# A change to a kernel

A Trainium2 kernel in Tile. Each change is traced through the code before it is run; then its result is given, and at the end why.

## The inputs

From the reference program:

~~~python
kernel_name = 'mk_xattn_seq_d1_seqx_r4_c0a098'
~~~

The reference program's inputs, by name, type and shape:

~~~text
x: float32 [2, 1024, 256]
ctx_768: float32 [2, 154, 192]
L0_xattn_ln1_g: float32 [256]
L0_xattn_ln1_b: float32 [256]
L0_xattn_ln2_g: float32 [256]
L0_xattn_ln2_b: float32 [256]
L0_xattn_ln3_g: float32 [256]
L0_xattn_ln3_b: float32 [256]
L0_xattn_sa_wq: float32 [256, 1024]
L0_xattn_sa_wk: float32 [256, 1024]
L0_xattn_sa_wv: float32 [256, 1024]
L0_xattn_sa_wo: float32 [1024, 256]
L0_xattn_sa_bo: float32 [256]
L0_xattn_ca_wq: float32 [256, 1024]
L0_xattn_ca_wk: float32 [192, 1024]
L0_xattn_ca_wv: float32 [192, 1024]
L0_xattn_ca_wo: float32 [1024, 256]
L0_xattn_ca_bo: float32 [256]
L0_xattn_ff_w1: float32 [256, 2048]
L0_xattn_ff_b1: float32 [2048]
L0_xattn_ff_w2: float32 [1024, 256]
L0_xattn_ff_b2: float32 [256]
~~~

## The kernel

This version passes the check below. Parts that the changes do not touch are left out, as marked.

~~~python
from contextlib import ExitStack
import concourse.bass as bass
import concourse.tile as tile
from concourse import mybir
from concourse.masks import make_identity
from concourse._compat import with_exitstack
F32 = mybir.dt.float32
AF = mybir.ActivationFunctionType
ALU = mybir.AluOpType
AX = mybir.AxisListType
P = 128
EPS = 1e-5
@with_exitstack
def tile_transformer_block(ctx: ExitStack, tc: tile.TileContext, a: dict, out: bass.AP):
# ... lines 15 to 17 left out
    B, S, D = x.shape
    T, DC = cond.shape[1:]
    DA = w["sa_wq"].shape[1]
    DF = w["ff_w2"].shape[0]
    DH = 64
    NPAIR = DA // (2 * DH)
    NQ = 4
    HP = NPAIR // NQ
    NT = S // P
    GT = 4
    NG = NT // GT
    NC = D // P
    HR = P // 2
    NH = D // HR
    CC = DC // 2
    KP = T // 2
    KB = 32
    NB = -(-T // KB)
    VC = 2 * P
    HB = 512
    QG = 2 * KB
    TP = NB * KB
    NM = P // QG
    QH = S // 2
    GH = QH // QG
    NK = HB // KB
    TG = HB // T
    NF = DF // P
    SH = GH // 2
# ... lines 47 to 49 left out
    const = ctx.enter_context(tc.tile_pool(name="const", bufs=1))
    one = ctx.enter_context(tc.tile_pool(name="one", bufs=1))
    wpool = ctx.enter_context(tc.tile_pool(name="w", bufs=1))
    p2 = ctx.enter_context(tc.tile_pool(name="p2", bufs=2))
    small = ctx.enter_context(tc.tile_pool(name="small", bufs=4))
    pt_ = ctx.enter_context(tc.tile_pool(name="pt", bufs=2))
    pp_ = ctx.enter_context(tc.tile_pool(name="pp", bufs=7))
    ps_m = ctx.enter_context(tc.tile_pool(name="ps_m", bufs=2, space=bass.MemoryType.PSUM))
    ps_o = ctx.enter_context(tc.tile_pool(name="ps_o", bufs=2, space=bass.MemoryType.PSUM))
    dram = ctx.enter_context(tc.tile_pool(name="dram", bufs=1, space=bass.MemoryType.DRAM))
    scored = ExitStack()
    ps_s = scored.enter_context(tc.tile_pool(name="ps_s", bufs=2, space=bass.MemoryType.PSUM))
    def mm_tile(name):
        return ps_m.tile([P, HB], F32, tag="mm", name=name)
    def sum_tile(name):
        return ps_o.tile([P, HB], F32, tag="po", name=name)
    xt = {
        (b, g): const.tile([P, GT, D], F32, tag=f"x{b}{g}", name=f"x{b}{g}")
        for b in range(B) for g in range(NG)
    }
    def load_x(queue, b, t):
        queue.dma_start(
            out=xt[b, t // GT][:, t % GT:t % GT + 2, :],
# ... lines 73 to 76 left out
    n_of = {n: w[n].shape[0] // (HR if n in twice else P) for n in names}
    n_rows = sum(n_of.values())
    cols = const.tile([P, n_rows], F32, tag="cols", name="cols")
# ... lines 80 to 86 left out
    rows = pp_.tile([n_rows - n_cols, P], F32, tag="P", name="rows")
    for t in range(0, NT // 2, 2):
        load_x(nc.sync, 0, t)
        load_x(nc.scalar, 0, NT // 2 + t)
    for n in names[:2]:
        for r0 in range(0, P, HR):
            (nc.scalar if n == names[0] else nc.sync).dma_start(
                out=cols[r0:r0 + HR, row_of[n]:row_of[n] + NH],
                in_=w[n].rearrange("(r p) -> p r", p=HR),
            )
    bias = {}
    def load_bias(n):
        bias[n] = one.tile([P, D], F32, tag="bias", name=n)
        nc.sync.dma_start(out=bias[n], in_=w[n].partition_broadcast(P))
    def load_rows(pool, tag, name, src, p, queue=nc.sync):
        c = src.shape[0] // p
        t = pool.tile([p, c, src.shape[1]], F32, tag=tag, name=name)
        queue.dma_start(out=t, in_=src.rearrange("(c p) f -> p c f", p=p))
        return t
    def load_slice(name, c0, n, p):
# ... lines 107 to 112 stand in the diff
            nc.sync.dma_start(out=t[r0:r0 + HR], in_=own.rearrange("(c p) f -> p c f", p=HR))
# ... lines 114 to 120 stand in the diff
    def load_ahead_parts():
        def tile_of_x(t):
            nc.sync.dma_start(
                out=xt[B - 1, t // GT][:, t % GT, :], in_=x[B - 1, t * P:(t + 1) * P, :])
        tiles = [lambda t=t: tile_of_x(t) for t in tile_order("sa")]
        slots = [u * 2 * SH + n for u in range(1, 3) for n in (0, 1, 4, 5)]
        return dict(zip(slots, tiles))
    def load_out(kind, b, g):
        t = wo[kind, b, g] = p2.tile([P, HP, D], F32, tag="wo", name=f"{kind}_wo{b}_{g}")
# ... lines 130 to 137 stand in the diff
        for f in range(0, P, p):
            nc.sync.dma_start(out=own[:, f:f + p], in_=w[n].rearrange("(r p) -> r p", p=p))
    cn = []
    for b in range(B):
        cn.append(pp_.tile([KP, 2, DC], F32, tag="P", name=f"cn{b}"))
        nc.sync.dma_start(out=cn[b], in_=cond[b].rearrange("(t p) d -> p t d", p=KP))
    load_bias("sa_bo")
    power = const.tile([P, 2], F32, tag="power", name="power")
    nc.gpsimd.memset(power, -0.5)
    ident = const.tile([P, P], F32, tag="ident", name="ident")
# ... lines 148 to 154 stand in the diff
    def turn_rows():
        pt = spare["bank"]("p_rows")
        nc.tensor.transpose(
            pt[:, :n_rows - n_cols], rows, ident[:n_rows - n_cols, :n_rows - n_cols]
        )
        return lambda: nc.scalar.copy(cols[:, n_cols:], pt[:, :n_rows - n_cols])
    def turn_context(b):
        pc = spare["bank"](f"pc{b}")
        for c in range(2):
            for i in range(2):
                nc.tensor.transpose(
                    pc[:CC, c * T + i * KP:c * T + (i + 1) * KP],
                    cn[b][:, i, c * CC:(c + 1) * CC], ident[:KP, :KP],
                )
        return lambda: nc.scalar.copy(
            ctxT[:, :, b * TP:b * TP + T], pc[:CC, :2 * T].rearrange("p (c k) -> p c k", c=2)
        )
    ends = const.tile([P, DA // 2], F32, tag="ends", name="ends")
    hT, vs, qk, oT = {}, {}, {}, {}
    spare = {"bank": mm_tile, "out": mm_tile, "turned": False}
    added = set()
    def norm_pieces(kind, b, first=False):
        ln = {"sa": "ln1", "ca": "ln2", "ff": "ln3"}[kind]
        g0, b0 = row_of[ln + "_g"], row_of[ln + "_b"]
        st = {}
        nh = NC if kind == "ff" else NH
# ... lines 181 to 188 stand in the diff
            nc.vector.bn_stats(s6, xt[b, order[t] // GT][:, order[t] % GT, :])
            nc.vector.bn_aggr(st["mv", t // 2 * 2][:, t % 2, :], s6)
        def deviation(t):
            mv = st["mv", t]
            var = small.tile([P, 2], F32, tag="var", name=f"var_{ln}_{b}_{t}")
            (nc.vector if first else nc.gpsimd).tensor_scalar(
                var, mv[:, :, 1], EPS, 1.0, op0=ALU.add, op1=ALU.mult
            )
            rstd = small.tile([P, 2], F32, tag="rstd", name=f"rstd_{ln}_{b}_{t}")
            nc.gpsimd.tensor_tensor(rstd, var, power, ALU.pow)
            st["rstd", t] = rstd
        def normalize(t):
            rstd = st["rstd", t]
            off = small.tile([P, 2], F32, tag="off", name=f"off_{ln}_{b}_{t}")
            nc.vector.scalar_tensor_tensor(
                off, st["mv", t][:, :, 0], -1.0, rstd, op0=ALU.mult, op1=ALU.mult
            )
            pool, tag = (one, "xn") if narrow(kind, b) and not first else (pp_, "P")
            xn = pool.tile([P, nh, 2, D // nh], F32, tag=tag, name=f"xn_{ln}_{b}_{t}")
            st["xn", t] = xn
            for i in range(2):
                xs = xt[b, order[t + i] // GT][:, order[t + i] % GT, :]
                xs, own = xs.rearrange("p (c d) -> p c d", c=nh), xn[:, :, i, :]
                if (kind, b) == ("ff", B - 1):
                    soon.append(lambda own=own, xs=xs, i=i: nc.scalar.activation(
                        own, xs, AF.Identity, bias=off[:, i:i + 1], scale=rstd[:, i:i + 1]))
                elif not narrow(kind, b) or first and i == 1:
# ... lines 216 to 220 left out
        def turn(t):
            n = 2 if first else 1
            bank = mm_tile if first and t == 2 else spare["bank"]
            ph = [bank(f"ph_{ln}_{b}_{t}_{i}") for i in range(n)]
            for i in range(2 * D // P):
                nc.tensor.transpose(
                    ph[i * n * P // (2 * D)][:, i % (2 * D // P // n) * P:][:, :P],
                    st["xn", t].rearrange("p c i d -> p (c i d)")[:, i * P:(i + 1) * P], ident)
            def store():
                k = NC * 2 * P // nh
                for c in range(nh):
                    own = st["hT"][:, c, t // 2 * k:(t // 2 + 1) * k]
                    turned = ph[c * n // nh][:, c % (nh // n) * k:][:, :k]
# ... lines 234 to 256 left out
        later.extend(lambda t=t: add(t) for t in range(NT))
        if b == B - 1 and kind != "ff":
            later.append(lambda: load_bias({"sa": "ca_bo", "ca": "ff_b2"}[kind]))
    def norm_beside(kind, b):
        after = {"sa": None, "ca": "sa", "ff": "ca"}[kind]
# ... lines 262 to 264 left out
        for fns, first in ((turn, 3), (stats, 0), (deviation, 1), (normalize, 2)):
            for i, fn in enumerate(fns):
                t = i if fns is stats else 2 * i + 1
                lag.setdefault(first + t // n, []).append((fn, fns is turn))
        for k in range(NT // n + 3):
            tiles = tile_order(kind)[k * n:(k + 1) * n]
            needs = [(after, b, half, t) for half in range(NQ) for t in tiles if after]
            def step(fns):
                done = [fn() for fn, _ in fns]
                return next((fn for fn in done if fn), None)
            parts = [lag[k]]
            if kind == "ca" and b == B - 1 or kind == "ff" and b < B - 1:
                parts = [[f for f in lag[k] if f[1] == turns] for turns in (True, False)]
            for fns in parts:
                if fns:
                    side.append(
                        (any(turns for _, turns in fns), needs, lambda fns=fns: step(fns)))
        if not narrow(kind, b):
            side.append((False, (), lambda: add_biases(kind, b)))
    def two_banks(name):
        return [mm_tile(f"{name}_{r}") for r in range(2)]
    def project_both(pq, wt, h, m, t0=0, n=S // 2, at=0):
        for c in range(NH):
            for f in range(0, P, m):
                for r in range(2):
                    own = slice(r * HR, (r + 1) * HR)
                    nc.tensor.matmul(
                        pq[r][f:f + m, at:at + n], lhsT=wt[own, c, f:f + m],
                        rhs=h[own, c, t0:t0 + n], start=(c == 0), stop=(c == NH - 1),
                        tile_position=(r * HR, f),
                    )
    def take_both(dst, pq, mul=None, t0=0, n=S // 2, shared=False):
        for r in range(2):
            k0, own = r * S // 2 + t0, pq[r][:, :n]
            if mul is not None:
                if shared and r:
                    nc.vector.tensor_scalar(
                        dst[:, k0:k0 + n], own, mul, 1.0, op0=ALU.mult, op1=ALU.mult)
                else:
                    nc.scalar.activation(dst[:, k0:k0 + n], own, AF.Copy, scale=mul)
                continue
            dk = dst.rearrange("p (h n j) -> p n h j", h=2, j=KB)[:, k0 // QG:(k0 + n) // QG]
            own = own.rearrange("p (n h j) -> p n h j", h=2, j=KB)
            if shared and r:
# ... lines 309 to 341 stand in the diff
    def self_unit(b, pr):
# ... lines 343 to 349 stand in the diff
        project_both(pq, wsl["sa", pr, "q"], hT["sa", b], m, t0, S // 2 - t0)
        return lambda: take_both(qk["sa", b, pr][0], pq, scale, t0, S // 2 - t0)
    def self_pieces(b, pr):
        def q():
# ... lines 354 to 371 stand in the diff
        for e in range(2):
            for i in range(HP):
                nc.tensor.matmul(
                    py[:, e * D:(e + 1) * D], lhsT=o[:, i, (t + e) * P:(t + e + 1) * P],
                    rhs=wo[kind, b, g][:, i, :], start=(i == 0), stop=(i == HP - 1),
                )
        xs = xt[b, t // GT][:, t % GT:t % GT + 2, :].rearrange("p t d -> p (t d)")
        def add():
# ... lines 380 to 383 left out
    def out_rounds(b, g, tiles):
        o = oT["sa", b, g]
        py = [bank(f"pr{b}_{g}_{t}") for bank, t in zip([sum_tile] * 2 + [mm_tile] * 2, tiles)]
        def cross(pair, swapped):
            for i in range(HP):
                for f in range(0, P, KB):
                    for r in (1, 0):
                        at = 2 * pair + (r ^ swapped)
                        own, t0 = slice(r * HR, (r + 1) * HR), tiles[at] * P + f
                        nc.tensor.matmul(
                            py[at][f:f + KB, :D], lhsT=o[own, i, t0:t0 + KB],
                            rhs=wo["sa", b, g][own, i, :],
                            start=swapped == 0 and i == 0, stop=swapped == 1 and i == HP - 1,
                            tile_position=(r * HR, f), skip_group_check=True)
        def second(pair):
            seen = small.tile([1, 1], F32, tag="seen", name=f"seen{b}_{g}_{tiles[2 * pair]}", bufs=1)
            nc.scalar.copy(seen, py[2 * pair][:1, :1])
            cross(pair, 1)
        def add(at):
            t = tiles[at]
            xs = xt[b, t // GT][:, t % GT, :]
            nc.vector.tensor_tensor(xs, py[at][:, :D], xs, ALU.add)
            added.add(("sa", b, g, t))
        for pair in range(2):
            cross(pair, 0)
        return [lambda pair=pair: second(pair) for pair in range(2)], [
            lambda at=at: add(at) for at in range(4)]
    def out_order(kind):
        return [t for t in tile_order("ff" if kind == "ca" else "ca") if t % 2 == 0]
    def scores(u, q, k, g):
        sc = ps_s.tile([P, 2, HB], F32, tag="s", name=f"s_{u}")
        for a4 in range(4):
            a2, h = divmod(a4, 2)
            for j in range(2):
                r = slice(j * DH, (j + 1) * DH)
                c = g * QG + a2 * KB
                nc.tensor.matmul(
                    sc[a4 * KB:(a4 + 1) * KB, j, :], lhsT=q[r, c:c + KB],
                    rhs=k[r, h * HB:(h + 1) * HB], start=True, stop=True,
                    tile_position=(j * DH, a4 * KB),
# ... lines 424 to 427 left out
    def exponents(u, sc, st, i, between=()):
        pr = pp_.tile([P, 2, HB], F32, tag="P", name=f"p_{u}")
# ... lines 430 to 437 left out
    def exchange(st, last=False):
# ... lines 439 to 449 left out
    def denominators(u, st, dd):
# ... lines 451 to 453 left out
        nc.gpsimd.tensor_tensor(zz, ee, st[:, :, 1].rearrange("p s i j -> p s (i j)"), ALU.mult)
# ... lines 455 to 457 left out
    def weigh(po, v, pT, t):
        for e in range(2):
            for a2 in range(2):
                r = slice(a2 * QG, (a2 + 1) * QG)
                n = 2 * t + (e ^ a2)
                for d in range(0, 2 * DH, KB):
                    nc.tensor.matmul(
                        po[a2][d:d + KB, :QH // 2],
                        lhsT=v[r, t, e, d:d + KB], rhs=pT[r, d // DH * NK + n, :],
                        start=(t == 0 and e == 0), stop=(t == NT - 1 and e == 1),
                        tile_position=(a2 * QG, d),
                    )
    work, outs = [], []
    side, lates = [], []
    stores, adds = [], []
    later, soon = [], []
    def run(piece):
        done = piece()
        if done is not None:
            (adds if getattr(done, "adds", False) else stores).append(done)
    def flush(queue):
        for fn in queue:
            fn()
        queue.clear()
    def run_work(n, n_side, bank=None, n_sum=0):
        while n > 0 and work:
            n -= work[0].banks
            run(work.pop(0))
        for _ in range(min(n_side, len(side))):
            needs_bank, needs, fn = side[0]
            if needs_bank and not bank and n <= 0 or not added.issuperset(needs):
                break
            if needs_bank and not bank:
                n -= 1
            spare["bank"] = bank or mm_tile
            run(fn)
            side.pop(0)
        for i in range(min(max(n, 0) + n_sum, len(outs))):
            spare["out"] = mm_tile if i < n else sum_tile
            run(outs.pop(0))
    def out_pieces(kind, b, half, tiles):
# ... lines 499 to 504 stand in the diff
        v = slot[p]
        v["rd"] = small.tile([P, 4], F32, tag="rd", name=f"rd_{p}")
        nc.vector.reciprocal(v["rd"], v["den"])
    def weighted(p, i, js=(0, 1)):
        v = slot[p]
        pr = v["members"][i]
        for j in js:
# ... lines 512 to 522 left out
        pr = v["members"][i]
# ... lines 524 to 526 left out
    def turn_group(p, i):
        if p < 0:
            return
        h, g = divmod(p, SH)
        if g == 0 and i == 0:
            halves[h] = pt_.tile([P, 2 * NK, QH // 2], F32, tag="pT", name=f"pT_{h}")
        c = (2 * g + i) * KB
        nc.vector.transpose(
            halves[h][:, :, c:c + KB],
# ... lines 536 to 539 left out
    def softmax_steps(p):
        before, older = slot.get(p - 1), slot.get(p - 2)
# ... lines 542 to 544 left out
        if before:
            before["dd"] = differences(p - 1, before["st"])
    def softmax_join(p):
        if p in slot:
            v = slot[p]
            v["ee"], v["den"] = denominators(p, v["st"], v["dd"])
    def self_values(h, part):
        b, pr = units[h // 2]
        if part == 0:
            halves[h, "po"] = [sum_tile(f"po_{h}_{a2}") for a2 in range(2)]
            if pr % HP == 0 and h % 2 == 0:
# ... lines 556 to 562 stand in the diff
        def store():
            for a2 in range(2):
                nc.scalar.copy(
                    dst.rearrange("p (g a i) -> p g a i", a=2, i=KB)[:, :, a2, :],
                    po[a2][:, :QH // 2].rearrange("p (g i) -> p g i", i=KB),
                )
        return store
# ... lines 570 to 576 stand in the diff
        if p >= 2:
            reciprocals(p - 2)
        maxima(sc[1], st, 1)
        def then(between, taken):
            members = [exponents(f"{p}_0", sc[0], st, 0, between[:1])]
            for fn in between[1:]:
                fn()
            softmax_steps(p)
            members.append(exponents(f"{p}_1", sc[1], st, 1))
# ... lines 586 to 588 left out
            exchange(st, p == SA - 1)
            slot[p] = {"st": st, "members": members}
            turn_group(p - 3, 1)
            for fn in taken:
                fn()
            if p >= 2:
                turn_group(p - 2, 0)
        return then
    held, kept, rounds = [], [], []
# ... lines 598 to 631 stand in the diff
    CG = [(t, min(TG, NT - t)) for t in range(0, NT, TG)]
    CA = len(CG) * NU
    crossed, pTc = {}, {}
    def cross_queries(b, pr, m=P, bank=mm_tile, tag="QT"):
        q = qk["ca", b, pr] = p2.tile([P, S], F32, tag=tag, name=f"q_ca{b}_{pr}")
        pq = [bank(f"pq_ca{b}_{pr}_{r}") for r in range(2)]
        project_both(pq, wsl["ca", pr, "q"], hT["ca", b], m)
        return lambda: take_both(q, pq, scale)
    def load_keys(pr, n):
        t = load_rows(wpool, "ck", f"ca_wk_{pr}", w["ca_wk"][:, pr * P:(pr + n) * P], CC)
        for i in range(n):
            wsl["ca", pr + i, "k"] = t[:, :, i * P:(i + 1) * P]
    def context_keys(pr, bank):
        pk = bank(f"pk_{pr}")
        for c in range(2):
            nc.tensor.matmul(
# ... lines 648 to 654 stand in the diff
        for c in range(2):
            nc.sync.dma_start(out=t[:, c], in_=own[:, c])
        wsl["ends"] = t
    vd = {
        (b, pr): dram.tile([TP, VC], F32, name=f"vd{b}_{pr}")
# ... lines 660 to 666 stand in the diff
                    r0 = (2 * b + half) * KB
                    nc.tensor.matmul(
                        pe[r0:r0 + KB, :], lhsT=ctxT[:, c, (b + 1) * TP - KB:(b + 1) * TP],
                        rhs=wsl["ends"][:, c, half, :], start=(c == 0), stop=(c == 1),
                        tile_position=(0, r0),
                    )
        def keep(b, pr):
            half, c0 = divmod(pr * P, DA // 2)
            last = (2 * b + half) * KB
            nc.sync.dma_start(out=vd[b, pr][P:, :], in_=ends[last:last + KB, c0:c0 + VC])
        def store():
            nc.scalar.copy(ends, pe)
            later.extend(
                lambda b=b, pr=pr: [keep(b, pr), keep(b, pr + 2)]
                for b in range(B) for pr in range(0, NPAIR, 4))
        return store
    def context_values(b, pr, bank=mm_tile):
        v = vs["ca", b, pr // 2] = pt_.tile([P, NB, VC], F32, tag="V", name=f"v_ca{b}_{pr}")
        pv = bank(f"pv_ca{b}_{pr}")
        for c in range(2):
            nc.tensor.matmul(
                pv[:, :VC], lhsT=ctxT[:, c, b * TP:b * TP + P],
                rhs=wsl["ca", pr, "v"][:, c, :], start=(c == 0), stop=(c == 1),
            )
        def store():
            own = one.tile([P, VC], F32, tag="own_v", name=f"own_v{b}_{pr}")
            nc.scalar.copy(own, pv[:, :VC])
            later.insert(0, lambda: nc.sync.dma_start(out=vd[b, pr][:P, :], in_=own))
# ... lines 695 to 699 left out
            later.insert(2, lambda: back(0))
            later.insert(3, lambda: back(2))
        return store
    def cross_pieces(b, pr):
        return [
            costing(2, lambda: cross_queries(b, pr, KB)),
            costing(2, lambda: cross_queries(*units[1], KB, tag="KT")),
        ]
    def cross_first(c):
# ... lines 709 to 715 stand in the diff
                r = slice(j * DH, (j + 1) * DH)
                nc.tensor.matmul(
                    sc[:, j, i * T:(i + 1) * T], lhsT=q[r, (t0 + i) * P:(t0 + i + 1) * P],
                    rhs=k[r, :], start=True, stop=True,
                )
        neg = small.tile([P, 2, 4], F32, tag="zz", name=f"neg_{c}")
        nc.vector.tensor_reduce(
            neg[:, :, :nt], sc[:, :, :nt * T].rearrange("p j (i k) -> p j i k", k=T), AX.X, ALU.max,
            negate=True,
        )
        def then(between=None):
            pr_ = pp_.tile([P, 2, TG, NB * KB], F32, tag="P", name=f"p_{c}")
            nc.gpsimd.memset(pr_[:, :, :, T:], 0.0)
            den = small.tile([P, 2, TG], F32, tag="den", name=f"den_{c}")
            for j in range(2):
                if j and between:
                    between()
                for i in range(nt):
                    nc.scalar.activation(
                        pr_[:, j, i, :T], sc[:, j, i * T:(i + 1) * T], AF.Exp,
                        bias=neg[:, j, i:i + 1], accum_out=den[:, j, i:i + 1],
                    )
            def late():
                rden = small.tile([P, 2, TG], F32, tag="rden", name=f"rden_{c}")
                nc.vector.reciprocal(rden[:, :, :nt], den[:, :, :nt])
                for j in range(2):
                    for i in range(nt):
                        nc.gpsimd.tensor_scalar(
                            pr_[:, j, i, :T], pr_[:, j, i, :T], rden[:, j, i:i + 1], 1.0,
# ... lines 745 to 749 left out
    def cross_turn(c):
        ui, n = divmod(c, len(CG))
        t0, nt = CG[n]
        pr_ = crossed.pop(c)
        for j in range(2):
            nc.vector.transpose(
                pTc["ring"][:, ui % 3, :, j, t0 * KB:(t0 + nt) * KB].rearrange(
# ... lines 757 to 759 left out
    def cross_values(ui, banks):
        b, pr = units[ui]
        v, v0 = vs["ca", b, pr // 2], pr % 2 * P
        if pr % HP == 0:
            oT["ca", b, pr // HP] = pt_.tile([P, HP, S], F32, tag="oT", name=f"o_ca{b}_{pr}")
        po = [bank(f"poc_{ui}_{a4}") for a4, bank in enumerate(banks)]
# ... lines 766 to 792 left out
    NPR = B * 2
    BT = S // 4
    FU = NPR * NF
    wsum, wh, ub, psum, pools = {}, {}, {}, {}, {}
    def hold_gated():
# ... lines 798 to 809 left out
        parts = [
# ... lines 811 to 813 left out
        parts.extend(lambda f=f: part2(f) for f in range(0, NF, 2))
        return w1, w2, parts
    def part_tile(name):
        return pools["f"].tile([P, HB], F32, tag="f", name=name)
    def weight_sums(n):
        if n == 0:
            for i in (1, 2):
                wsum[i] = p2.tile([P, DF], F32, tag="KT", name=f"w1s{i}")
        if n == DF // (2 * P):
            wsum[4] = p2.tile([P, DF], F32, tag="QT", name="w1s4")
        f = n * 2 * P % DF
        own = slice(f, f + 2 * P)
        (g0, a0), (g1, a1) = ([w1[:, c, h, own] for h in (1, 0)] for c in range(NC))
# ... lines 827 to 835 left out
    def token_sums(pair):
        b, t0 = divmod(pair * 2 * BT, S)
        h = hT["ff", b]
        own = [[h[:, c, t0 + j * BT:t0 + (j + 1) * BT] for j in range(2)] for c in range(NC)]
        t = pp_.tile([P, 3, BT], F32, tag="P", name=f"hs{pair}")
# ... lines 841 to 848 left out
    def product(n, i, into, first):
        pair, f = divmod(n, NF)
        own = slice(f * P, (f + 1) * P)
        lhs = {
            1: w1[:, 0, 1, own], 2: w1[:, 1, 1, own], 3: wsum[4][:, own], 4: w1[:, 1, 0, own],
            5: wsum[1][:, own], 6: wsum[2][:, own], 7: w1[:, 0, 0, own],
        }[i]
        nc.tensor.matmul(
            into[:, :BT], lhsT=lhs, rhs=wh[pair][i], start=first, stop=True,
            skip_group_check=True)
    def gate_first(n):
        pair, f = divmod(n, NF)
# ... lines 861 to 868 stand in the diff
        own = pp_.tile([P, 4, BT], F32, tag="P", name=f"own{n}")
        pa = mm_tile(f"pa{n}")
        psum[n] = (pa, part_tile(f"pb{n}"), part_tile(f"pc{n}"), own)
        product(n, 1, pa, True)
        nc.scalar.copy(own[:, 0, :], pa[:, :BT])
        if n:
            gate_last(n - 1)
        product(n, 6, psum[n][1], True)
        nc.vector.tensor_tensor(own[:, 1, :], psum[n][1][:, :BT], own[:, 0, :], ALU.add)
        product(n, 5, psum[n][2], True)
        nc.vector.tensor_tensor(own[:, 2, :], psum[n][2][:, :BT], own[:, 0, :], ALU.add)
    def biases(n):
        c = row_of["ff_b1"] + n % NF
        return cols[:, c:c + 1], cols[:, c + NF:c + NF + 1]
    def gate_second(n):
        pair, f = divmod(n, NF)
        pa, pb, pc, own = psum[n]
        ba, bg = biases(n)
        product(n, 2, pa, False)
        nc.scalar.activation(own[:, 3, :], pa[:, :BT], AF.Gelu, bias=bg)
        product(n, 7, pb, False)
        nc.vector.scalar_tensor_tensor(
            own[:, 2, :], pb[:, :BT], ba, own[:, 2, :], op0=ALU.add, op1=ALU.add)
        product(n, 3, pc, False)
        nc.vector.tensor_tensor(own[:, 1, :], pc[:, :BT], own[:, 1, :], ALU.add)
        nc.scalar.activation(own[:, 1, :], own[:, 1, :], AF.Gelu, bias=bg)
        nc.gpsimd.tensor_tensor(ub[pair][1][:, f, :], own[:, 2, :], own[:, 1, :], ALU.mult)
    def gate_last(n):
        pair, f = divmod(n, NF)
        pa, pb, pc, own = psum.pop(n)
        product(n, 4, pb, False)
        nc.vector.scalar_tensor_tensor(
            own[:, 0, :], pb[:, :BT], biases(n)[0], own[:, 0, :], op0=ALU.add, op1=ALU.add)
        nc.gpsimd.tensor_tensor(ub[pair][0][:, f, :], own[:, 0, :], own[:, 3, :], ALU.mult)
        if f == NF - 1:
            early, late = (1, 4, 2), (5, 6, 3, 7)
            if pair == NPR - 1:
                sums.extend((pair, i, m) for m in early for i in range(TF))
                sums.extend((pair, i, m) for i in range(TF) for m in late)
            else:
                sums.extend((pair, i, m) for i in range(TF) for m in early + late)
    sums, summed = [], {}
    half = {}
    def hold_sums():
        wx = pt_.tile([P, 2 * NK, QH // 2], F32, tag="pT", name="wx").rearrange("p a b -> p (a b)")
        n2 = NF // 2 * BT
        half["t"] = {
            i: wpool.tile([P, NF // 2, P], F32, tag=tag, name=f"w2s{i}", bufs=2 if tag == "wq" else 1)
# ... lines 917 to 943 left out
    def partial(pair, i, m):
        if m == 1:
            bank = mm_tile if pair == NPR - 1 and i else sum_tile
            summed[pair, i] = [bank(f"pf{pair}_{i}_{r}") for r in range(2)]
        into, own = summed[pair, i]
        at = {2: 0, 3: 1, 4: 2, 5: 3}.get(m)
# ... lines 950 to 985 left out
    with tc.manual_schedule():
        stats, deviation, normalize, turn = norm_pieces("sa", 0, True)
        spare["bank"] = sum_tile
        def emit(*pieces):
            for piece in pieces:
                run(piece)
            flush(stores)
        self_unit(*units[0])
        own = [ps_s.tile([P, 2, HB], F32, tag="s", name=f"first_{r}") for r in range(2)]
        banks = {"q": [own[r][:, 0, :] for r in range(2)], "k": [own[r][:, 1, :] for r in range(2)]}
        def part(what, i):
            at = banks[what] if i < 2 else banks["k2"]
            project_both(at, wsl["sa", 0, what], hT["sa", 0], P, i * P, P, i % 2 * P)
        def take(what, i):
            at = banks[what] if i < 2 else banks["k2"]
            take_both(qk["sa", 0, 0]["qk".index(what)], at, scale if what == "q" else None,
                      i * P, 2 * P, shared=True)
        for _ in range(27):
# ... lines 1004 to 1008 left out
        part("q", 0)
        part("k", 0)
# ... lines 1011 to 1014 left out
        part("q", 1)
        emit(normalize[3])
        copies()
        part("k", 1)
        copies = turn[3]()
        banks["k2"] = two_banks("first_k")
        part("k", 2)
# ... lines 1022 to 1024 left out
        part("k", 3)
        take("k", 2)
        load_keys(0, 3)
        ahead = load_ahead_parts()
        ahead[0] = lambda: load_weights("sa", units[1][1], "k")
        ahead[1] = lambda: load_weights("sa", units[1][1], "q")
        side.append((True, (), lambda: together(*(lambda b=b: turn_context(b) for b in range(B)))))
        side.append((True, (), lambda: context_keys(0, sum_tile)))
        side.append((True, (), lambda: together(*(
# ... lines 1034 to 1040 stand in the diff
            if p in (3 * SH, 2 * SH * (NPAIR + 1) + SH):
                norm_beside("sa" if p == 3 * SH else "ca", int(p == 3 * SH))
            if p == SA - SH:
                work.extend(held)
                held.clear()
            ui, n = divmod(p, 2 * SH)
# ... lines 1047 to 1053 stand in the diff
                adds.pop(0)()
            adds.extend(taken[2:])
            flush(kept)
            if later and (p < 4 or n in (2, 4, 6) and p < SA - 2):
                later.pop(0)()
            if p in ahead:
# ... lines 1060 to 1084 stand in the diff
        for c in range(CA):
            if c == 0:
                pTc["ring"] = pt_.tile(
                    [P, 2 * NK, QH // 2], F32, tag="pT", name="pT_ca"
                ).rearrange("p a b -> p (a b)")[:, :3 * 2 * NB * NT * KB].rearrange(
                    "p (u n j q) -> p u n j q", u=3, n=NB, j=2)
            if c == SH:
                out_pieces("sa", B - 1, NQ - 1, out_order("sa"))
                w1, w2, parts = hold_gated()
                add_biases("ca", 0)
                others = later[:] + [lambda: None] * (len(parts) - len(later))
                later[:] = [fn for pair in zip(parts, others) for fn in pair] + others[len(parts):]
            ui, n = divmod(c, len(CG))
            nxt = units[ui + 1] if ui + 1 < NU else None
            if n == 0:
                cross_beside(ui)
            elif n == 1 and 1 <= ui < NU - 2:
                load_weights("ca", units[ui + 2][1], "q")
            elif n == 2 and nxt and ui:
                load_weights("ca", nxt[1], "v")
            flush(adds)
            between = None
            if c < 2:
                if c == 0:
                    turn_group(SA - 3, 1)
                reciprocals(SA + c - 2)
                factors(SA + c - 2)
            then = cross_first(c)
            if c < 2:
                weighted(SA + c - 2, 0)
                weighted_beside(SA + c - 2, 1)
                if c == 0:
                    slot[SA - 1]["dd"] = differences(SA - 1, slot[SA - 1]["st"])
                    between = lambda: softmax_join(SA - 1)
            flush(stores)
            flush(lates)
            if n == 0 and ui > 1:
                own, between = cross_values(ui - 2, [mm_tile] * 2 + [sum_tile] * 2)
                lates.append(then(between))
                own()
            else:
                lates.append(then(between))
            if c < 2:
                turn_group(SA + c - 2, 0)
                turn_group(SA + c - 2, 1)
# ... lines 1130 to 1171 left out
        pools["f"] = ctx.enter_context(
            tc.tile_pool(name="ps_f", bufs=4, space=bass.MemoryType.PSUM))
        flush(adds)
        for k in range(2 * FU):
# ... lines 1176 to 1208 left out
            pair, at = divmod(k - 5, 2 * NF)
# ... lines 1210 to 1243 left out
~~~

## The check

Each version is built for the chip and then run in the instruction-level simulator with its race detector on. The run must end, and the outputs must be finite and agree with the reference within bounds. A version can fail by a data race, a semaphore race, a deadlock, NaN or inf, wrong values, a read of memory that it has not written, or a refusal by the build. The simulator fills memory that was never written with NaN and refuses most reads of bytes that still belong to an earlier tile. Tile gives a tile its slot at its first write; tiles of one tag take their slots in the order in which the code first writes them, while other ready work may be reordered; a deadlock over slots is found when the kernel is built.

## Change 1, to the kernel above

~~~diff
--- before.py
+++ after.py
@@ -107,6 +107,14 @@
         own = w[name][:, c0:c0 + n]
         if p != HR:
             return load_rows(wpool, name[3:], f"{name}_{c0}", own, p)
+        if n == VC:
+            t = wpool.tile([P, NH, n], F32, tag=name[3:], name=f"{name}_{c0}")
+            own = own.rearrange("(c p) f -> p c f", p=HR)
+            return t, [
+                lambda r0=r0, c=c: nc.sync.dma_start(
+                    out=t[r0:r0 + HR, c:c + 2, :], in_=own[:, c:c + 2, :])
+                for c in range(0, NH, 2) for r0 in range(0, P, HR)
+            ]
         t = wpool.tile(
             [P, NH, n], F32, tag=name[3:], name=f"{name}_{c0}", bufs=2 if name[3:] == "wq" else 1)
         for r0 in range(0, P, HR):
@@ -114,7 +122,10 @@
         return t
     wsl, wo = {}, {}
     def load_weights(kind, pr, what):
-        if kind == "sa" or what == "q":
+        if kind == "sa" and what == "v":
+            wsl[kind, pr, what], parts = load_slice(f"{kind}_w{what}", pr * P, VC, HR)
+            return parts
+        elif kind == "sa" or what == "q":
             wsl[kind, pr, what] = load_slice(f"{kind}_w{what}", pr * P, P, HR)
         elif pr % 2 == 0:
             wsl[kind, pr, what] = load_slice(f"{kind}_w{what}", pr * P, VC, CC)
@@ -130,8 +141,10 @@
         c0 = g * HP * P
         nc.sync.dma_start(
             out=t, in_=w[f"{kind}_wo"][c0:c0 + HP * P, :].rearrange("(i p) d -> p i d", p=P))
-    for what in "qkv":
+    for what in "qk":
         load_weights("sa", 0, what)
+    for part in load_weights("sa", 0, "v"):
+        part()
     for n in names[2:]:
         own = rows[row_of[n] - n_cols:row_of[n] - n_cols + n_of[n], :]
         p = HR if n in twice else P
@@ -148,7 +161,16 @@
     make_identity(nc, ident)
     ctxT = const.tile([CC, 2, B * TP], F32, tag="ctxT", name="ctxT")
     nc.gpsimd.memset(ctxT, 0.0)
-    kT = const.tile([P, NPAIR, B * TP], F32, tag="kT", name="kT")
+    third_v = const.tile([P, NT, 2, P], F32, tag="third_v", name="third_v")
+    NKD = NPAIR - 2
+    flat_v = third_v.rearrange("p t e d -> p (t e d)")
+    homes = [p2.tile([P, NC * S], F32, tag="hT", name=f"home{b}") for b in range(B)]
+    kd = dram.tile([P, NKD, B * TP], F32, name="kd")
+    def by_key(flat):
+        return flat[:, :NKD * B * TP].rearrange("p (r n) -> p r n", r=NKD)
+    staged, kept_keys, late_keys = by_key(homes[B - 1]), by_key(flat_v), {}
+    def key_home(pr):
+        return kept_keys[:, pr, :] if pr < NKD else late_keys[pr]
     def together(*pieces):
         dones = [piece() for piece in pieces]
         return lambda: [done() for done in dones]
@@ -181,8 +203,7 @@
         order = tile_order(kind)
         def stats(t):
             if t == 0:
-                st["hT"] = hT[kind, b] = p2.tile(
-                    [P, nh, NC * S // nh], F32, tag="hT", name=f"hT_{ln}_{b}")
+                st["hT"] = hT[kind, b] = homes[b].rearrange("p (c n) -> p c n", c=nh)
             if t % 2 == 0:
                 st["mv", t] = small.tile([P, 2, 2], F32, tag="mv", name=f"mv_{ln}_{b}_{t}")
             s6 = small.tile([P, 6], F32, tag="st", name=f"st_{ln}_{b}_{t}")
@@ -309,33 +330,35 @@
                 nc.vector.tensor_copy(dk, own)
             else:
                 nc.scalar.copy(dk, own)
-    def project_self_values(v, pv, wt, h, i0, n, soon):
-        for i in range(i0, i0 + n):
+    def project_self_values(v, pv, wt, h, i0):
+        for i in range(2):
             for c in range(NH):
-                for r in range(2):
-                    own = slice(r * HR, (r + 1) * HR)
-                    nc.tensor.matmul(
-                        pv[r][:, i * P:(i + 1) * P], lhsT=h[own, c, i * P:(i + 1) * P],
-                        rhs=wt[own, c, :], start=(c == 0), stop=(c == NH - 1),
-                        tile_position=(r * HR, 0),
-                    )
+                for f in range(0, P, KB):
+                    for r in range(2):
+                        own, t0 = slice(r * HR, (r + 1) * HR), (i0 + i) * P + f
+                        nc.tensor.matmul(
+                            pv[r][f:f + KB, i * VC:(i + 1) * VC], lhsT=h[own, c, t0:t0 + KB],
+                            rhs=wt[own, c, :], start=(c == 0), stop=(c == NH - 1),
+                            tile_position=(r * HR, f),
+                        )
         def store():
-            tiles = [slice(r * GT + i0, r * GT + i0 + n) for r in range(2)]
             for r in range(2):
-                nc.scalar.copy(
-                    v[:, tiles[r], 0, :],
-                    pv[r][:, i0 * P:(i0 + n) * P].rearrange("p (t d) -> p t d", d=P))
-            if i0 + n == GT:
-                move()
-        def other_half():
-            nc.sync.dma_start(out=v[:QG, :, 1, :], in_=v[QG:, :, 0, :])
-            nc.sync.dma_start(out=v[QG:, :, 1, :], in_=v[:QG, :, 0, :])
-        def move():
-            if soon:
-                other_half()
-            else:
-                later.append(other_half)
+                for e in range(2):
+                    t0 = r * GT + i0
+                    nc.scalar.copy(
+                        v[e][:, t0:t0 + 2, 0, :],
+                        pv[r].rearrange("p (t e d) -> p t e d", t=2, e=2)[:, :, e, :])
+            if i0 + 2 == GT:
+                for move in half_moves(v[0]):
+                    move()
+                moves.extend(half_moves(v[1]))
         return store
+    def half_moves(v):
+        return [
+            lambda: nc.sync.dma_start(out=v[:QG, :, 1, :], in_=v[QG:, :, 0, :]),
+            lambda: nc.sync.dma_start(out=v[QG:, :, 1, :], in_=v[:QG, :, 0, :]),
+        ]
+    moves, values_of, ahead_values = [], {}, []
     def costing(n, fn):
         fn.banks = n
         return fn
@@ -343,7 +366,6 @@
         qk["sa", b, pr] = (
             p2.tile([P, S], F32, tag="QT", name=f"q_sa{b}_{pr}"),
             p2.tile([P, S], F32, tag="KT", name=f"k_sa{b}_{pr}"),
-            pt_.tile([P, NT, 2, P], F32, tag="V", name=f"v_sa{b}_{pr}"),
         )
     def self_queries(b, pr, m=KB, t0=0):
         pq = two_banks(f"pq_sa{b}_{pr}")
@@ -354,18 +376,21 @@
             self_unit(b, pr)
             return self_queries(b, pr)
         def k():
-            pk = [sum_tile(f"pk_sa{b}_{pr}_{r}") for r in range(2)]
+            pk = two_banks(f"pk_sa{b}_{pr}")
             project_both(pk, wsl["sa", pr, "k"], hT["sa", b], KB)
             return lambda: take_both(qk["sa", b, pr][1], pk)
-        return [costing(2, q), costing(2, k)] + value_pieces(b, pr, 1)
-    def value_pieces(b, pr, parts, soon=True):
-        n = GT // parts
-        return [
-            costing(2, lambda i=i: project_self_values(
-                qk["sa", b, pr][2], two_banks(f"pv_sa{b}_{pr}_{i}"), wsl["sa", pr, "v"],
-                hT["sa", b], i * n, n, soon))
-            for i in range(parts)
-        ]
+        return [costing(2, q), costing(2, k)]
+    def value_pieces(u, bank):
+        (b, pr), n = units[u], GT // 2
+        def piece(i0):
+            if i0 == 0:
+                for e in range(2):
+                    values_of[u + e] = third_v if u + e in in_third else pt_.tile(
+                        [P, NT, 2, P], F32, tag="V", name=f"v_sa{u + e}")
+            return project_self_values(
+                [values_of[u + e] for e in range(2)],
+                [bank(f"pv_sa{u}_{i0}_{r}") for r in range(2)], wsl["sa", pr, "v"], hT["sa", b], i0)
+        return [costing(2, lambda i0=i0: piece(i0)) for i0 in range(0, GT, n)]
     def out_piece(kind, b, g, t):
         o = oT[kind, b, g]
         py = spare["out"](f"py_{kind}{b}_{g}_{t}")
@@ -499,6 +524,7 @@
         outs.extend(lambda t=t: out_piece(kind, b, half, t) for t in tiles)
     units = [(b, pr) for b in range(B) for pr in range(NPAIR)]
     NU = len(units)
+    in_third = (3, 6, 9, 13)
     SA = 2 * SH * NU
     slot, halves = {}, {}
     def reciprocals(p):
@@ -556,7 +582,7 @@
                 oT["sa", b, pr // HP] = pt_.tile([P, HP, S], F32, tag="oT", name=f"o_sa{b}_{pr}")
         po = halves[h, "po"]
         for t in range(NT // 2 * part, NT // 2 * (part + 1)):
-            weigh(po, qk["sa", b, pr][2], halves[h], t)
+            weigh(po, values_of[h // 2], halves[h], t)
         if part == 0:
             return None
         dst = oT["sa", b, pr // HP][:, pr % HP, (h % 2) * QH:(h % 2 + 1) * QH]
@@ -570,7 +596,7 @@
     def self_first(p):
         b, pr = units[p // (2 * SH)]
         g = p % (2 * SH)
-        q, k, _ = qk["sa", b, pr]
+        q, k = qk["sa", b, pr]
         st = small.tile([P, 2, 2, 2, 2], F32, tag="st8", name=f"st_{p}")
         sc = [scores(f"{p}_{i}", q, k, 2 * g + i) for i in range(2)]
         maxima(sc[0], st, 0)
@@ -598,34 +624,58 @@
     def self_beside(ui):
         nxt = self_pieces(*units[ui + 1]) if ui + 1 < NU else cross_pieces(*units[0])
         if ui + 1 < NU:
+            if ui == 1:
+                nxt.insert(1, costing(2, context_ends))
+            if ui % 2:
+                ahead_values.extend(value_pieces(ui + 1, sum_tile))
+                nxt.append(ahead_values.pop(0))
+            elif ahead_values:
+                nxt.insert(1, ahead_values.pop(0))
             work.extend(nxt)
         else:
             work.extend(nxt[:1])
             held.extend(nxt[1:])
-        if ui >= HP:
-            ob, og = divmod((ui - HP) // HP, NQ)
-            t0 = (ui % HP) * 2
-            rounds.append((ob, og, [t + e for t in out_order("sa")[t0:t0 + 2] for e in range(2)]))
+        if ui >= HP and ui % HP == 0:
+            ob, og = divmod(ui // HP - 1, NQ)
+            for t0 in range(0, NG * 2, 2):
+                rounds.append(
+                    (ob, og, [t + e for t in out_order("sa")[t0:t0 + 2] for e in range(2)]))
         if ui in (4, 6):
             add_biases("sa", (ui - 4) // 2)
+    coming = []
+    to_dram = [(1, 3), (1, 6), (1, 7), (2, 1), (2, 7), (3, 3)]
+    from_dram = [(NU - 2, n) for n in (5, 6, 7)] + [(NU - 1, n) for n in (0, 1, 3)]
     def load_ahead(p):
         ui, n = divmod(p, 2 * SH)
-        for what in "qkv":
-            at = {"q": 2, "k": 3, "v": 2 * SH - 1}[what] + 3 * (ui == 0 and what != "v")
-            if n != at or ui + 2 >= NU and what == "k":
+        for what in "qk":
+            if n != (2 if what == "q" and ui else 2 * SH - 2 - (what == "q")):
                 continue
             if ui + 2 < NU:
                 load_weights("sa", units[ui + 2][1], what)
-            elif ui + 2 == NU or what == "q":
+            elif what == "q":
                 load_weights("ca", units[ui + 2 - NU][1], what)
+        if n == 0 and ui > 1 and ui % 2 and ui + 1 < NU:
+            coming.extend(load_weights("sa", units[ui + 1][1], "v"))
+        for _ in range(min(2, len(coming))):
+            coming.pop(0)()
+        if moves and ui % 2 == 0 and n in (SH, SH + 1):
+            moves.pop(0)()
+        if n == 2 * SH - 1 and ui + 2 == NU:
+            load_weights("ca", units[0][1], "v")
+        if (ui, n) in to_dram:
+            i = to_dram.index((ui, n))
+            nc.sync.dma_start(out=kd[:, i, :], in_=staged[:, i, :])
+        if (ui, n) in from_dram:
+            i = from_dram.index((ui, n))
+            nc.sync.dma_start(out=kept_keys[:, i, :], in_=kd[:, i, :])
         if p == SA - SH:
             load_weights("ca", units[2][1], "q")
-        if n == 2 * SH - 2 and ui % HP == 1 and p < SA - 2:
+        if n == SH and ui % HP == 1 and p < SA - SH:
             k = ui // HP
             load_out("sa", *divmod(k, NQ))
         if p == 3:
             load_keys(3, 3)
-        if p == SH + 1:
+        if p == SH:
             load_ends()
         if p == SA - SH - 6:
             load_keys(6, 2)
@@ -648,7 +698,11 @@
                 pk[:, :B * TP], lhsT=wsl["ca", pr, "k"][:, c, :], rhs=ctxT[:, c, :],
                 start=(c == 0), stop=(c == 1),
             )
-        return lambda: nc.scalar.copy(kT[:, pr, :], pk[:, :B * TP])
+        return lambda: nc.scalar.copy(
+            staged[:, pr, :] if pr < NKD else late_keys[pr], pk[:, :B * TP])
+    def hold_late_keys():
+        late_keys[NKD] = one.tile([P, B * TP], F32, tag="xn", name="k_6")
+        late_keys[NKD + 1] = wpool.tile([P, B * TP], F32, tag="wk", name="k_7")
     def load_ends():
         t = pt_.tile([CC, 2, 2, DA // 2], F32, tag="oT", name="ca_wv_ends")
         own = w["ca_wv"].rearrange("(c p) (h f) -> p c h f", p=CC, h=2)
@@ -660,7 +714,7 @@
         for b in range(B) for pr in range(0, NPAIR, 2)
     }
     def context_ends():
-        pe = mm_tile("pe")
+        pe = sum_tile("pe")
         for c in range(2):
             for b in range(B):
                 for half in range(2):
@@ -709,7 +763,7 @@
         ui, n = divmod(c, len(CG))
         b, pr = units[ui]
         t0, nt = CG[n]
-        q, k = qk["ca", b, pr], kT[:, pr, b * TP:b * TP + T]
+        q, k = qk["ca", b, pr], key_home(pr)[:, b * TP:b * TP + T]
         sc = ps_s.tile([P, 2, HB], F32, tag="s", name=f"sc_{c}")
         for i in range(nt):
             for j in range(2):
@@ -861,8 +915,7 @@
         if f == 0:
             one_u = pt_.tile([P, NF, BT], F32, tag="oT" if pair % 2 else "V", name=f"u{pair}_0")
             if pair == 0:
-                other = kT.rearrange("p a b -> p (a b)")[:, :NF * BT].rearrange(
-                    "p (f t) -> p f t", f=NF)
+                other = flat_v[:, :NF * BT].rearrange("p (f t) -> p f t", f=NF)
             else:
                 other = pt_.tile([P, NF, BT], F32, tag="oT" if pair % 2 else "V", name=f"u{pair}_1")
             ub[pair] = (one_u, other)
@@ -1034,7 +1087,7 @@
             lambda pr=pr: context_keys(pr, sum_tile) for pr in (1, 2)))))
         side.append((True, (), turn_rows))
         work.append(costing(2, lambda: self_queries(*units[0], P, 2 * P)))
-        work.extend(value_pieces(*units[0], 2, False))
+        work.extend(value_pieces(0, mm_tile))
         for p in range(SA):
             if p % (2 * SH) == 0:
                 self_beside(p // (2 * SH))
@@ -1047,7 +1100,7 @@
             then = self_first(p)
             flush(stores)
             between, taken = (), ()
-            if rounds and n == (2 if ui == NU - 1 else 2 * SH - 2):
+            if rounds and n == (2 if ui % 2 else 2 * SH - 2):
                 between, taken = out_rounds(*rounds.pop(0))
             then(between, taken[:2])
             if adds:
@@ -1060,25 +1113,24 @@
                 ahead[p]()
             load_ahead(p)
             if p < 2 * SH - 1 or p % SH in (1, 2):
-                run_work(2 if p < SA - SH else 1, n == SH + 1 or p < SH, sum_tile)
+                if not between:
+                    run_work(2 if p < SA - SH else 1, n == SH + 1 or p < SH, sum_tile)
                 if n == SH + 1:
                     stores.reverse()
                 if p == LAG:
-                    load_weights("sa", units[1][1], "v")
-                if p == 3 * SH + 2:
-                    run(context_ends)
+                    coming.extend(load_weights("sa", units[2][1], "v"))
+                if p == SH + 1:
+                    for pr in (3, 4):
+                        run(lambda: context_keys(pr, mm_tile))
                 elif p == SH + 2:
-                    run(lambda: together(*(
-                        lambda pr=pr: context_keys(pr, sum_tile) for pr in (3, 4))))
-                    flush(stores)
+                    run(lambda: context_keys(5, mm_tile))
                 elif p == SA - 2:
+                    hold_late_keys()
                     run(lambda: context_values(*units[0]))
-                    for pr in (6, 7):
+                    for pr in range(NKD, NPAIR):
                         run(lambda: context_keys(pr, sum_tile))
                     flush(stores)
             else:
-                if p == SH + 3:
-                    kept.append(context_keys(5, mm_tile))
                 run(lambda: self_values(p // SH - 1 - (p % SH == 0), int(p % SH == 0)))
                 if n == SH - 1:
                     run_work(0, 1)
~~~

### Trace

1. The hunks in order:
 - `load_slice` with `n == VC` returns a [P, NH, 256] `wv` tile and four DMA lambdas. `load_weights` returns those parts for sa v, and the prologue runs them.
 - `kT` goes. `third_v`, `homes` (tag `hT`), DRAM `kd`, and views `staged` and `kept_keys` come in. `stats` takes `hT` from `homes[b]`.
 - `project_self_values` makes two units at once; `half_moves`, `moves`, `values_of` are new. `self_pieces` k uses mm banks, and `value_pieces` takes a bank.
 - `self_beside`, `rounds` and `load_ahead` are re-timed; keys go to and from DRAM. `hold_late_keys` uses tags `xn` and `wk`. `context_ends` uses a sum bank.
 - `cross_first` reads `key_home`; `gate_first` reuses `flat_v`. The main loop skips `run_work` when `between` is set and moves the key projections.

2. Sizes. `context_values` and `ends` imply NB=5, TP=160, B=2. With NPAIR=8, S=1024, D=256: NT=8, SH=4, NU=16, SA=128, HP=2. `staged` and `kept_keys` take 6·320=1920 of 2048 floats. Const loses 10240 B for `kT` and gains 8192 B; `wv` grows from 2048 to 4096 B. The net is zero. `flat_v[:, :NF * BT]` needs NF≤8, which agrees with u tiles sharing the V tag.

3. Value projection. `pv[r][f:f + KB, i * VC:(i + 1) * VC]` writes 256 columns. i=0 and i=1 fill one 2 KiB bank. Does `start` at i=1 destroy i=0? All c of i=0 have finished, and the Trainium skill (PSUM) says `first_mm` clears written-bits rather than data. Inside one i, each f is its own quadrant. Row tiles r=0 and r=1 write different banks. The store's "(t e d)" split with e the 128-column half matches weights for pr and pr+1. This place holds.

4. Early work queue. Work starts as q0, v, v, then q1, k1, so p=0..4 empty it. Side pieces (context, key 0, keys 1 and 2, rows) go at p=0..3. Question: do keys 3 and 4 on mm at p=5 collide with two unread mm tiles? At p=5 work is empty, and k1's store was flushed at p=5 before `run_work`. Both slots become available. Keys 3 and 4 are stored at p=6, key 5 is made at p=6 and stored at p=7. `load_keys(3,3)` at p=3 follows the last use of keys 1 and 2 at p=2. No cycle.

5. Does `hT["sa", 1]`, which is `homes[1]`, overwrite keys still staged? Saves are at p=11, 14, 15, 17, 23, 27, all after p=7. `norm_beside("sa",1)` starts at p=12. Side pieces run at n=3 without a bank and n=5 with one: p=13, 19, 21, then p=27. The first turn is no sooner than step 3 and needs a bank, so at p=27 `run_work(0, 1)` does not run it. It runs at p=29 and its store at p=30. The last save is at p=27, traced earlier, so Tile makes the write wait for the read.

6. Reuse of `homes[0]`: the last read of sa 0 is unit 7's projection within ui=6; the ca norm starts at p=76. For `homes[1]`, first sa reads are at ui=7, after the turns finish around ui=6, and the last are at ui=14, before cross-phase rewriting. The order holds.

7. Work per unit. ui=1: q at n=1, `context_ends` at 2, k at 5, v at 6. Later odd ui: q at 1, round at 2, k at 5, v at 6. Even ui: q at 1, second v at 2, k at 5, round at 6. Each fits despite skipped turns. Next k weights load at n=6, after the `wk` read at n=5. q weights load at n=2, after the read at n=1.

8. Weights v. For ui=3, four parts are queued at n=0 and emitted by n=1; matmuls are at n=6 and ui=4 n=2. The previous tile's last read is ui=2 n=2. For unit 2 the load hangs on `LAG`, whose value is left out; `coming` drains two parts per later trip. ui=13 loads unit 14, and ca v comes at ui=14 n=7, after n=2. No read precedes its load in the lines visible.

9. Sum banks. `po` is made at n=3 and n=7 and stored at n=5 and n=1. A side turn at n=5 is stored at n=6, before v takes two sum tiles at n=6; v is stored at n=7 before `po` is made. v at n=2 is stored at n=3 likewise. In rounds the two sum tiles are added inside `then`; the two mm tiles are added in the next two trips, before mm is needed at n=1 or n=5. No slot cycle.

10. Homes of values. Unit u's last read is at ui=u+1 n=4; pairs are first written at n=7 of the preceding odd ui. Units 0,1 take V,V. At p=15 unit 1 is live: 2 takes V and 3 takes third. At ui=3 unit 3 is live: 4,5 take V,V. At ui=5 unit 5 is live: 6 third, 7 V. At ui=7 unit 7 is live: 8 V, 9 third, with 6 finished at n=4. Then 10,11 V,V; 12 V, 13 third; 14,15 V,V. At most three are live. Unit u's moves are issued at n=3 of u, before its read at n=7; unit u+1's are popped at n=4 and 5 of u. For units 0 and 1 the second store is at p=3 and the moves follow by p=5.

11. Reloaded keys. The first load into `third_v` is at (14,5); unit 13's last read is h=27 part 1 at (14,4). Loads end at (15,3), before cross c=0. Save and load use the same index i in `kd`, written long before. The later reuse by `ub[0]` comes after the crosses.

12. `hold_late_keys` at p=126: `wk` was last read at ui=14 n=5. `xn` belongs to narrow norms, and ca 0's should have turned by ui=14. Would a cross-phase norm want `xn` while `k_6` is live? `narrow` is left out. The explicit `add_biases` calls for sa and ca 0, against the side call under `if not narrow`, are consistent with ca 1 and ff 0 not being narrow. Nothing printed makes a cycle.

13. Output rounds. oT of g=0 is stored at ui=2 n=5; rounds are at ui=2 n=6 and ui=3 n=2. `wo` is loaded at ui=1 n=4. The two rounds cover eight tiles. `load_ends` at p=4 takes one oT slot, read at p=10; oT(0,1) is first written much later. `context_ends` at p=10 takes a sum tile freed at p=9.

14. Forecast: no fault is established. The riskiest new access is the staging of keys in `homes[B - 1]`, closed by `from_dram`/`to_dram` timing: the last save at (3,3) precedes the first turned store at p=30. Remaining doubt is over the unseen `narrow`, `LAG` and slot tags of the gated phase. A pass is expected.

Verdict before the run: it passes the check (chance of passing: 75 in 100).

### Result

The version passed the check. It also gave the right result on a Trainium2 chip.

## Why change 1 passed

A near version deadlocked:

~~~text
DeadlockException: Deadlock detected!
Tile v_sa2_1328 (needed by I-1418, InstTensorCopy from kernel.py::348) is waiting for a slot of tag 'V' of pool 'pt' (bufs=2); all of that tag's slots are held by v_sa0_443, v_sa1_444.
Tile po_1_0_1447 (needed by I-1449, InstMatmult from kernel.py::489) is waiting for a slot of tag 'po' of pool 'ps_o' (bufs=2); all of that tag's slots are held by pv_sa2_0_0_1329, pv_sa2_0_1_1330.
If the tiles on a line above must be live at the same time, raise bufs= for their tag or give some of them another tag.
  line 1289, in kernel: with tile.TileContext(nc) as tc:
~~~

From that version to this one (the hunks that bear on the fault; 5 others are left out):

~~~diff
--- before.py
+++ after.py
@@ -359,5 +359,5 @@
             lambda: nc.sync.dma_start(out=v[QG:, :, 1, :], in_=v[:QG, :, 0, :]),
         ]
-    moves, values_of = [], {}
+    moves, values_of, ahead_values = [], {}, []
     def costing(n, fn):
         fn.banks = n
@@ -625,6 +625,11 @@
         nxt = self_pieces(*units[ui + 1]) if ui + 1 < NU else cross_pieces(*units[0])
         if ui + 1 < NU:
+            if ui == 1:
+                nxt.insert(1, costing(2, context_ends))
             if ui % 2:
-                nxt = [fn for pair in zip(nxt, value_pieces(ui + 1, sum_tile)) for fn in pair]
+                ahead_values.extend(value_pieces(ui + 1, sum_tile))
+                nxt.append(ahead_values.pop(0))
+            elif ahead_values:
+                nxt.insert(1, ahead_values.pop(0))
             work.extend(nxt)
         else:
~~~

The easiest break is over slots: a value piece holds both `po` banks until its store gets a `V` slot, and unit ui-1 still has `po` matmuls to run at n=3.

The near version interleaved the pieces with `for pair in zip(nxt, value_pieces(ui + 1, sum_tile))`, giving q, v, k, v. At ui=1 the first value piece ran at n=2, p=10. Its copy at p=11 needed a slot for `v_sa2`, but `v_sa0` and `v_sa1` held both. `v_sa0` is last read by h=1, part 1, at p=12. That half needs `po_1_0` at p=11, and `pv_sa2_0_0` and `pv_sa2_0_1` held both `po` slots. The message prints exactly this cycle.

Here `nxt.append(ahead_values.pop(0))` puts the piece after k. At ui=1 `context_ends` takes n=2, k takes n=5, and the value piece n=6. Its copy comes at p=15, after the p=12 read of `v_sa0`; `po` is made after that copy. The second piece goes to the next unit's n=2, where its two tiles already have slots.

The rule comes from the message and the task's slot rule: a slot is taken at first write and kept until the last access. The version also ran correctly on the chip.

The trace in hindsight. The forecast was right. Steps 7, 9 and 10 together decided it: the value piece at n=6, its store at n=7 before `po` is made, and unit u's last read at ui=u+1 n=4, which recounts to p=8u+12. Step 14 named key staging as the riskiest access; the near version's run points instead to the slots closed in steps 9 and 10. Steps 5, 8 and 12 rested partly on left-out lines (the step count inside `norm_beside`, `LAG`, `narrow`). The pass settles those doubts for this version, including `k_6` under tag `xn`.

To carry over. When a projection that fills PSUM slots is moved earlier in a software pipeline, check that its store's destination slot is freed by reads that do not themselves need those same PSUM slots while the projection holds them. Do this by counting the trip of the store against the trip of the old tile's last read.
